# A change to a kernel

A Trainium2 kernel in Tile for eight cores. Each change is traced through the code before it is run; then its result is given, and at the end why.

## The inputs

From the reference program:

~~~python
kernel_name = 'mk_xattn_seq_d1_seqx_r4_9772ff'
~~~

The reference program's inputs, by name, type and shape, before any split over the cores:

~~~text
x: bfloat16 [16, 256, 256]
ctx_768: bfloat16 [16, 256, 192]
L0_xattn_ln1_g: bfloat16 [256]
L0_xattn_ln1_b: bfloat16 [256]
L0_xattn_ln2_g: bfloat16 [256]
L0_xattn_ln2_b: bfloat16 [256]
L0_xattn_ln3_g: bfloat16 [256]
L0_xattn_ln3_b: bfloat16 [256]
L0_xattn_sa_wq: bfloat16 [256, 1024]
L0_xattn_sa_wk: bfloat16 [256, 1024]
L0_xattn_sa_wv: bfloat16 [256, 1024]
L0_xattn_sa_wo: bfloat16 [1024, 256]
L0_xattn_sa_bo: bfloat16 [256]
L0_xattn_ca_wq: bfloat16 [256, 1024]
L0_xattn_ca_wk: bfloat16 [192, 1024]
L0_xattn_ca_wv: bfloat16 [192, 1024]
L0_xattn_ca_wo: bfloat16 [1024, 256]
L0_xattn_ca_bo: bfloat16 [256]
L0_xattn_ff_w1: bfloat16 [256, 2048]
L0_xattn_ff_b1: bfloat16 [2048]
L0_xattn_ff_w2: bfloat16 [1024, 256]
L0_xattn_ff_b2: bfloat16 [256]
~~~

## The kernel

This version passes the check below.

~~~python
from concourse import mybir
import concourse.bass as bass
from concourse.masks import make_identity
BF = mybir.dt.bfloat16
F32 = mybir.dt.float32
ALU = mybir.AluOpType
ACT = mybir.ActivationFunctionType
CORES = ("core_a", "core_b", "hbm")
P = 128
NB = 2
H = 16
EPS = 1e-5
NWARM = 10
def input_shard_spec():
    return {"x": (CORES, None, None), "ctx_768": (CORES, None, None)}
def kernel(tc, ins, outs):
    nc = tc.nc
    with (
        tc.sbuf_pool(name="const", bufs=1) as cst,
        tc.sbuf_pool(name="work", bufs=2) as wk,
        tc.psum_pool(name="psS", bufs=2) as psS,
        tc.psum_pool(name="psO", bufs=1) as psO,
        tc.psum_pool(name="psP", bufs=2) as psP,
        tc.manual_schedule(engines={mybir.EngineType.PE}),
    ):
        emit(tc, nc, ins, outs[0], cst, wk, psS, psO, psP)
def emit(tc, nc, ins, out, cst, wk, psS, psO, psP):
    g = lambda n: ins["L0_xattn_" + n]
    x = ins["x"]
    vec1 = cst.tile([4, 128], BF, name="vec1")
    vec2 = cst.tile([24, 128], BF, name="vec2")
    def loadv(t, r, n, k):
        nc.scalar.dma_start(out=t[r : r + k, :], in_=g(n)[:].rearrange("(c p) -> c p", p=128))
    xt = [cst.tile([P, 2, 256], BF, name=f"x{b}") for b in range(NB)]
    ct = [cst.tile([P, 2, 192], BF, name=f"c{b}") for b in range(NB)]
    def loadx(b):
        nc.sync.dma_start(out=xt[b][:], in_=x[b].rearrange("(p j) d -> p j d", j=2))
    def loadc(b):
        nc.sync.dma_start(out=ct[b][:], in_=ins["ctx_768"][b].rearrange("(p j) d -> p j d", j=2))
    def loadw(name, k, c, n):
        t = cst.tile([k, c, n], BF, name=name)
        nc.sync.dma_start(out=t[:], in_=g(name)[:, :].rearrange("(c k) n -> k c n", k=k))
        return t
    loadx(0)
    loadv(vec1, 0, "ln1_g", 2)
    loadv(vec1, 2, "ln1_b", 2)
    sa_wq = loadw("sa_wq", 128, 2, 1024)
    sa_wk = loadw("sa_wk", 128, 2, 1024)
    sa_wv = loadw("sa_wv", 128, 2, 1024)
    loadx(1)
    for i, n in enumerate(("ln2_g", "ln2_b", "ln3_g", "ln3_b")):
        loadv(vec2, 2 * i, n, 2)
    loadv(vec2, 8, "ff_b1", 16)
    sa_wo = loadw("sa_wo", 128, 8, 256)
    loadc(0)
    loadc(1)
    ca_wk = loadw("ca_wk", 96, 2, 1024)
    ca_wv = loadw("ca_wv", 96, 2, 1024)
    ca_wq = loadw("ca_wq", 128, 2, 1024)
    ca_wo = loadw("ca_wo", 128, 8, 256)
    ff_w1 = loadw("ff_w1", 128, 2, 2048)
    ff_w2 = loadw("ff_w2", 128, 8, 256)
    ident = cst.tile([P, P], BF, name="ident")
    make_identity(nc, ident[:])
    mhalf = cst.tile([P, 2], F32, name="mhalf")
    nc.gpsimd.memset(mhalf[:], -0.5)
    bias = {}
    for n in ("sa_bo", "ca_bo", "ff_b2"):
        t = cst.tile([P, 256], BF, name=n)
        nc.gpsimd.dma_start(out=t[:], in_=g(n)[:].unsqueeze(0).broadcast_to([P, 256]))
        bias[n] = t
    warm = cst.tile([P, 512], BF, name="warm")
    nc.vector.memset(warm[:], 0.0)
    for _ in range(NWARM):
        pw = psP.tile([P, 512], F32, name="pw", tag="pp")
        nc.tensor.matmul(pw[:], warm[:, :128], warm[:], start=True, stop=True)
    def vec_cols(t, n, name):
        pv = psP.tile([P, n], BF, name="pv", tag="pp")
        nc.tensor.transpose(pv[:], t[:], ident[:n, :n])
        c = cst.tile([P, n], F32, name=name)
        nc.vector.tensor_copy(c[:], pv[:])
        return c
    vcs = {}
    def lngb(i, c):
        t, o = (vcs[1], 0) if i == 0 else (vcs[2], 4 * (i - 1))
        return t[:, o + c : o + c + 1], t[:, o + 2 + c : o + 3 + c]
    def ln_stats(i, b, xin):
        st = wk.tile([P, 2, 6], F32, name="st")
        mv = wk.tile([P, 2, 2], F32, name="mv")
        ve = wk.tile([P, 2], F32, name="ve")
        rs = wk.tile([P, 2], F32, name="rs")
        z = wk.tile([P, 2, 256], BF, name="z")
        for j in range(2):
            nc.vector.bn_stats(st[:, j, :], xin[:, j, :])
            nc.vector.bn_aggr(mv[:, j, :], st[:, j, :])
        nc.gpsimd.tensor_scalar(ve[:], mv[:, :, 1], EPS, None, ALU.add)
        nc.gpsimd.tensor_tensor(rs[:], ve[:], mhalf[:], ALU.pow)
        for j in range(2):
            nc.vector.tensor_scalar(z[:, j, :], xin[:, j, :], mv[:, j, 0:1], rs[:, j : j + 1], ALU.subtract, ALU.mult)
        return z
    def ln_T(i, b, z):
        pt = psP.tile([P, 2, 256], BF, name="pt", tag="pp")
        for j in range(2):
            for c in range(2):
                nc.tensor.transpose(pt[:, c, j * 128 : (j + 1) * 128], z[:, j, c * 128 : (c + 1) * 128], ident[:])
        hT = cst.tile([P, 2, 256], BF, name=f"hT{i}{b}")
        for c in range(2):
            gc, bc = lngb(i, c)
            nc.vector.tensor_scalar(hT[:, c, :], pt[:, c, :], gc, bc, ALU.mult, ALU.add)
        return hT
    evi = [0]
    def evac(o, i):
        evi[0] += 1
        if evi[0] % 5 in (0, 2):
            nc.vector.tensor_copy(o, i)
        else:
            nc.scalar.copy(o, i)
    def unitT(w, hT, o, m2):
        ps = psP.tile([P, 2, 256], F32, name="ps", tag="pp")
        for mm in range(2):
            m = m2 * 2 + mm
            for c in range(2):
                nc.tensor.matmul(ps[:, mm, :], w[:, c, m * 128 : (m + 1) * 128], hT[:, c, :], start=c == 0, stop=c == 1)
        evac(o[:, m2 * 2 : m2 * 2 + 2, :], ps[:])
    def unitV(w, hT, o, kt, hf):
        ps = psP.tile([P, 8, 64], F32, name="ps", tag="pp")
        for c in range(2):
            nc.tensor.matmul(ps[:], hT[:, c, kt * 128 : (kt + 1) * 128], w[:, c, hf * 512 : (hf + 1) * 512], start=c == 0, stop=c == 1)
        evac(o[:, kt, hf * 8 : (hf + 1) * 8, 0:64], ps[:])
    def newv(name):
        o = cst.tile([P, 2, H, 65], BF, name=name)
        nc.gpsimd.memset(o[:, :, :, 64:65], 1.0)
        return o
    newq = lambda name: cst.tile([P, 8, 256], BF, name=name)
    T = {}
    for a in "sc":
        for b in range(NB):
            T["q", a, b] = newq(f"q{a}{b}")
            T["k", a, b] = newq(f"k{a}{b}")
            T["v", a, b] = newv(f"v{a}{b}")
            T["oT", a, b] = newq(f"oT{a}{b}")
    hT = {}
    cT = {}
    W = {("q", "s"): sa_wq, ("k", "s"): sa_wk, ("v", "s"): sa_wv, ("q", "c"): ca_wq, ("k", "c"): ca_wk, ("v", "c"): ca_wv}
    def src(t, a, b):
        if a == "s":
            return hT[0, b]
        return hT[1, b] if t == "q" else cT[b]
    def QK(t, a, b, u):
        return lambda: unitT(W[t, a], src(t, a, b), T[t, a, b], u)
    def V(a, b, kt, hf):
        return lambda: unitV(W["v", a], src("v", a, b), T["v", a, b], kt, hf)
    def tr_ctx(b):
        t = cst.tile([96, 2, 256], BF, name=f"cT{b}")
        pt = psP.tile([96, 2, 256], BF, name="pt", tag="pp")
        for j in range(2):
            for c in range(2):
                nc.tensor.transpose(pt[:, c, j * 128 : (j + 1) * 128], ct[b][:, j, c * 96 : (c + 1) * 96], ident[:])
        evac(t[:], pt[:])
        cT[b] = t
    def addbias(xin, b, name):
        o = cst.tile([P, 2, 256], F32, name=name)
        nc.gpsimd.tensor_tensor(o[:], xin[:], b[:].unsqueeze(1).broadcast_to([P, 2, 256]), ALU.add)
        return o
    res = {}
    zt = {}
    def outproj_half(a, b, qt):
        w = sa_wo if a == "s" else ca_wo
        if qt == 0:
            T["x", a, b] = cst.tile([P, 2, 256], F32, name=f"x{a}{b}")
        o = T["x", a, b]
        ps = psP.tile([P, 256], F32, name="ps", tag="pp")
        for c in range(8):
            nc.tensor.matmul(ps[:], T["oT", a, b][:, c, qt * 128 : (qt + 1) * 128], w[:, c, :], start=c == 0, stop=c == 7)
        nc.vector.tensor_tensor(o[:, qt, :], ps[:], res[a, b][:, qt, :], ALU.add)
        if qt == 1:
            i = 1 if a == "s" else 2
            zt[i, b] = ln_stats(i, b, o)
            res["c" if a == "s" else "f", b] = addbias(o, bias["ca_bo" if a == "s" else "ff_b2"], f"res{a}{b}")
    def OP(a, b, qt):
        return lambda: outproj_half(a, b, qt)
    def LNT(i, b):
        def f():
            hT[i, b] = ln_T(i, b, zt[i, b])
        return f
    groups = [(a, b, gi) for a in "sc" for b in range(NB) for gi in range(4)]
    ptiles = {}
    otile = {}
    def S(n):
        a, b, gi = groups[n]
        qT, kT = T["q", a, b], T["k", a, b]
        ss = []
        for i in range(2):
            hp = 2 * gi + i
            s = psS.tile([P, 2, 2, 256], F32, name="s")
            for kt in range(2):
                for j in range(2):
                    r = slice(64 * j, 64 * j + 64)
                    nc.tensor.matmul(s[:, j, kt, :], kT[r, hp, kt * 128 : (kt + 1) * 128], qT[r, hp, :], start=True, stop=True)
            ss.append(s)
        for i in range(2):
            p = wk.tile([P, 2, 2, 256], BF, name="p", bufs=4)
            nc.scalar.activation(p[:], ss[i][:], ACT.Exp, scale=0.125)
            ptiles[n, i] = p
    def AV(n):
        a, b, gi = groups[n]
        v = T["v", a, b]
        o = psO.tile([P, 2, 512], F32, name="o")
        otile[n] = o
        for i in range(2):
            p = ptiles[n, i]
            hp = 2 * gi + i
            ov = o[:, i, 0:260].rearrange("p (a b c) -> p a b c", a=2, b=2)
            for qt in range(2):
                for j in range(2):
                    for kt in range(2):
                        nc.tensor.matmul(ov[:, qt, j, :], p[:, j, kt, qt * 128 : (qt + 1) * 128], v[:, kt, 2 * hp + j, :], start=kt == 0, stop=kt == 1)
        ov = o[:, :, 0:260].rearrange("p i (a c) -> p i a c", a=4)
        rec = recs[:, n]
        nc.vector.reciprocal(rec[:], ov[:, :, :, 64:65])
        on = wk.tile([P, 2, 4, 64], BF, name="on", bufs=3)
        nc.vector.tensor_tensor(on[:], ov[:, :, :, 0:64], rec[:].broadcast_to([P, 2, 4, 64]), ALU.mult)
        ptiles[n] = on
    def TR(n):
        a, b, gi = groups[n]
        on = ptiles[n]
        pt = psP.tile([P, 2, 2, 128], BF, name="pt2", tag="pp")
        for i in range(2):
            for qt in range(2):
                nc.tensor.transpose(pt[:, i, qt, :], on[:, i, 2 * qt : 2 * qt + 2, :].rearrange("p a b -> p (a b)"), ident[:])
        nc.vector.tensor_copy(T["oT", a, b][:, 2 * gi : 2 * gi + 2, :], pt[:].rearrange("p i a b -> p i (a b)"))
    recs = cst.tile([P, 16, 2, 4, 1], F32, name="recs")
    fin = [[cst.tile([P, 256], BF, name=f"fin{b}{qt}") for qt in range(2)] for b in range(NB)]
    u = [cst.tile([P, 8, 256], BF, name=f"u{b}") for b in range(NB)]
    def FF1(b, m2):
        def f():
            s = psS.tile([P, 2, 2, 256], F32, name="s")
            h3 = hT[2, b]
            for i in range(2):
                m = 2 * m2 + i
                for t in (1, 0):
                    mm = m + 8 * t
                    for c in range(2):
                        nc.tensor.matmul(s[:, i, t, :], ff_w1[:, c, mm * 128 : (mm + 1) * 128], h3[:, c, :], start=c == 0, stop=c == 1)
            for i in range(2):
                m = 2 * m2 + i
                ge = wk.tile([P, 256], BF, name="ge", bufs=4)
                nc.scalar.activation(ge[:], s[:, i, 1, :], ACT.Gelu, bias=vcs[2][:, 16 + m : 17 + m])
                nc.vector.scalar_tensor_tensor(u[b][:, m, :], s[:, i, 0, :], vcs[2][:, 8 + m : 9 + m], ge[:], ALU.add, ALU.mult)
        return f
    def FF2(b, qt):
        def f():
            ps = psP.tile([P, 256], F32, name="ps", tag="pp")
            for c in range(8):
                nc.tensor.matmul(ps[:], u[b][:, c, qt * 128 : (qt + 1) * 128], ff_w2[:, c, :], start=c == 0, stop=c == 7)
            nc.vector.tensor_tensor(fin[b][qt][:], ps[:], res["f", b][:, qt, :], ALU.add)
        return f
    zt[0, 0] = ln_stats(0, 0, xt[0])
    vcs[1] = vec_cols(vec1, 4, "lnc1")
    hT[0, 0] = ln_T(0, 0, zt[0, 0])
    zt[0, 1] = ln_stats(0, 1, xt[1])
    for b in range(NB):
        res["s", b] = addbias(xt[b], bias["sa_bo"], f"xb{b}")
    def VEC2():
        vcs[2] = vec_cols(vec2, 24, "lnc2")
    CTX = lambda b: (lambda: tr_ctx(b))
    s0 = [QK("q", "s", 0, 0), QK("k", "s", 0, 0)]
    plan = {
        0: [QK("q", "s", 0, 1), QK("k", "s", 0, 1), V("s", 0, 0, 0), V("s", 0, 1, 0)],
        1: [QK("q", "s", 0, 2), QK("k", "s", 0, 2), V("s", 0, 0, 1), V("s", 0, 1, 1), LNT(0, 1)],
        2: [QK("q", "s", 0, 3), QK("k", "s", 0, 3), QK("q", "s", 1, 0), QK("k", "s", 1, 0)],
        3: [QK("q", "s", 1, 1), QK("k", "s", 1, 1), V("s", 1, 0, 0), V("s", 1, 1, 0)],
        4: [QK("q", "s", 1, 2), V("s", 1, 0, 1), QK("k", "s", 1, 2), VEC2, V("s", 1, 1, 1), OP("s", 0, 0), OP("s", 0, 1)],
        5: [QK("q", "s", 1, 3), QK("k", "s", 1, 3), CTX(0), QK("k", "c", 0, 0), V("c", 0, 0, 0)],
        6: [CTX(1), V("c", 0, 1, 0), LNT(1, 0), QK("k", "c", 0, 1), QK("q", "c", 0, 0)],
        7: [QK("q", "c", 0, 1), V("c", 0, 0, 1), V("c", 0, 1, 1), QK("k", "c", 0, 2)],
        8: [QK("q", "c", 0, 2), QK("k", "c", 0, 3), QK("q", "c", 0, 3), OP("s", 1, 0), OP("s", 1, 1)],
        9: [QK("k", "c", 1, 0), V("c", 1, 0, 0), V("c", 1, 1, 0)],
        10: [QK("k", "c", 1, 1), LNT(1, 1), QK("q", "c", 1, 0)],
        11: [QK("q", "c", 1, 1), QK("k", "c", 1, 2), V("c", 1, 0, 1)],
        12: [V("c", 1, 1, 1), QK("q", "c", 1, 2), QK("k", "c", 1, 3), OP("c", 0, 0), OP("c", 0, 1)],
        13: [QK("q", "c", 1, 3)],
        14: [LNT(2, 0)],
        15: [],
    }
    for f in s0:
        f()
    for n in range(16):
        S(n)
        fl = list(plan[n])
        if n == 0:
            for f in fl:
                f()
            continue
        k1 = max(0, min(1, len(fl) - 2))
        for f in fl[:k1]:
            f()
        AV(n - 1)
        for f in fl[k1 : k1 + 2]:
            f()
        TR(n - 1)
        for f in fl[k1 + 2 :]:
            f()
    groups8 = [list(range(8))]
    every = [[cst.tile([P, 8, 256], BF, name=f"ev{b}{qt}") for qt in range(2)] for b in range(NB)]
    with tc.collective(replica_groups=groups8, shared_outs=[every[b][qt][:] for b in range(NB) for qt in range(2)], sems=4) as cc:
        incs = {}
        def send(b, qt):
            e = every[b][qt]
            incs[b, qt] = cc.remote_dma_broadcast_einops(e[:], fin[b][qt][:], remote_sem=cc.sems[2 * b + qt], repeat="R p f -> S p R f")
        FF1(0, 0)()
        AV(15)
        FF1(0, 1)()
        TR(15)
        outproj_half("c", 1, 0)
        outproj_half("c", 1, 1)
        FF1(0, 2)()
        FF1(0, 3)()
        FF2(0, 0)()
        send(0, 0)
        FF2(0, 1)()
        send(0, 1)
        LNT(2, 1)()
        for m in range(4):
            FF1(1, m)()
        FF2(1, 0)()
        send(1, 0)
        FF2(1, 1)()
        send(1, 1)
        ov = out[:, :, :].rearrange("(r b) (p j) d -> b j p r d", b=2, j=2)
        for b in range(NB):
            for qt in range(2):
                cc.wait_inc(cc.sems[2 * b + qt], incs[b, qt], acquire=[every[b][qt][:]])
                nc.sync.dma_start(out=ov[b, qt], in_=every[b][qt][:])
~~~

## The check

Each version is built for the chip and then run in the instruction-level simulator with its race detector on. The run must end, and the outputs must be finite and agree with the reference within bounds. A version can fail by a data race, a semaphore race, a deadlock, NaN or inf, wrong values, a read of memory that it has not written, or a refusal by the build. The simulator fills memory that was never written with NaN and refuses most reads of bytes that still belong to an earlier tile. Tile gives a tile its slot at its first write; tiles of one tag take their slots in the order in which the code first writes them, while other ready work may be reordered; a deadlock over slots is found when the kernel is built.

## Change 1, to the kernel above

~~~diff
--- before.py
+++ after.py
@@ -10,7 +10,7 @@
 NB = 2
 H = 16
 EPS = 1e-5
-NWARM = 10
+NWARM = 13
 def input_shard_spec():
     return {"x": (CORES, None, None), "ctx_768": (CORES, None, None)}
 def kernel(tc, ins, outs):
@@ -21,7 +21,7 @@
         tc.psum_pool(name="psS", bufs=2) as psS,
         tc.psum_pool(name="psO", bufs=1) as psO,
         tc.psum_pool(name="psP", bufs=2) as psP,
-        tc.manual_schedule(engines={mybir.EngineType.PE}),
+        tc.manual_schedule(engines={mybir.EngineType.PE, mybir.EngineType.Pool, mybir.EngineType.SP}),
     ):
         emit(tc, nc, ins, outs[0], cst, wk, psS, psO, psP)
 def emit(tc, nc, ins, out, cst, wk, psS, psO, psP):
@@ -30,7 +30,7 @@
     vec1 = cst.tile([4, 128], BF, name="vec1")
     vec2 = cst.tile([24, 128], BF, name="vec2")
     def loadv(t, r, n, k):
-        nc.scalar.dma_start(out=t[r : r + k, :], in_=g(n)[:].rearrange("(c p) -> c p", p=128))
+        nc.sync.dma_start(out=t[r : r + k, :], in_=g(n)[:].rearrange("(c p) -> c p", p=128))
     xt = [cst.tile([P, 2, 256], BF, name=f"x{b}") for b in range(NB)]
     ct = [cst.tile([P, 2, 192], BF, name=f"c{b}") for b in range(NB)]
     def loadx(b):
@@ -41,17 +41,23 @@
         t = cst.tile([k, c, n], BF, name=name)
         nc.sync.dma_start(out=t[:], in_=g(name)[:, :].rearrange("(c k) n -> k c n", k=k))
         return t
-    loadx(0)
+    nc.scalar.dma_start(out=xt[0][:], in_=x[0].rearrange("(p j) d -> p j d", j=2))
     loadv(vec1, 0, "ln1_g", 2)
     loadv(vec1, 2, "ln1_b", 2)
-    sa_wq = loadw("sa_wq", 128, 2, 1024)
-    sa_wk = loadw("sa_wk", 128, 2, 1024)
-    sa_wv = loadw("sa_wv", 128, 2, 1024)
+    def loadw_cols(name, parts):
+        t = cst.tile([128, 2, 1024], BF, name=name)
+        w = 1024 // parts
+        for i in range(parts):
+            nc.sync.dma_start(out=t[:, :, i * w : (i + 1) * w], in_=g(name)[:, i * w : (i + 1) * w].rearrange("(c k) n -> k c n", k=128))
+        return t
+    sa_wq = loadw_cols("sa_wq", 2)
+    sa_wk = loadw_cols("sa_wk", 2)
+    sa_wv = loadw_cols("sa_wv", 1)
     loadx(1)
+    sa_wo = loadw("sa_wo", 128, 8, 256)
     for i, n in enumerate(("ln2_g", "ln2_b", "ln3_g", "ln3_b")):
         loadv(vec2, 2 * i, n, 2)
     loadv(vec2, 8, "ff_b1", 16)
-    sa_wo = loadw("sa_wo", 128, 8, 256)
     loadc(0)
     loadc(1)
     ca_wk = loadw("ca_wk", 96, 2, 1024)
@@ -62,13 +68,6 @@
     ff_w2 = loadw("ff_w2", 128, 8, 256)
     ident = cst.tile([P, P], BF, name="ident")
     make_identity(nc, ident[:])
-    mhalf = cst.tile([P, 2], F32, name="mhalf")
-    nc.gpsimd.memset(mhalf[:], -0.5)
-    bias = {}
-    for n in ("sa_bo", "ca_bo", "ff_b2"):
-        t = cst.tile([P, 256], BF, name=n)
-        nc.gpsimd.dma_start(out=t[:], in_=g(n)[:].unsqueeze(0).broadcast_to([P, 256]))
-        bias[n] = t
     warm = cst.tile([P, 512], BF, name="warm")
     nc.vector.memset(warm[:], 0.0)
     for _ in range(NWARM):
@@ -87,14 +86,12 @@
     def ln_stats(i, b, xin):
         st = wk.tile([P, 2, 6], F32, name="st")
         mv = wk.tile([P, 2, 2], F32, name="mv")
-        ve = wk.tile([P, 2], F32, name="ve")
         rs = wk.tile([P, 2], F32, name="rs")
         z = wk.tile([P, 2, 256], BF, name="z")
         for j in range(2):
             nc.vector.bn_stats(st[:, j, :], xin[:, j, :])
             nc.vector.bn_aggr(mv[:, j, :], st[:, j, :])
-        nc.gpsimd.tensor_scalar(ve[:], mv[:, :, 1], EPS, None, ALU.add)
-        nc.gpsimd.tensor_tensor(rs[:], ve[:], mhalf[:], ALU.pow)
+        nc.gpsimd.tensor_scalar(rs[:], mv[:, :, 1], EPS, -0.5, ALU.add, ALU.pow)
         for j in range(2):
             nc.vector.tensor_scalar(z[:, j, :], xin[:, j, :], mv[:, j, 0:1], rs[:, j : j + 1], ALU.subtract, ALU.mult)
         return z
@@ -257,6 +254,11 @@
         return f
     zt[0, 0] = ln_stats(0, 0, xt[0])
     vcs[1] = vec_cols(vec1, 4, "lnc1")
+    bias = {}
+    for n in ("sa_bo", "ca_bo", "ff_b2"):
+        t = cst.tile([P, 256], BF, name=n)
+        nc.gpsimd.dma_start(out=t[:], in_=g(n)[:].unsqueeze(0).broadcast_to([P, 256]))
+        bias[n] = t
     hT[0, 0] = ln_T(0, 0, zt[0, 0])
     zt[0, 1] = ln_stats(0, 1, xt[1])
     for b in range(NB):
~~~

### Trace

1. The diff, in order.
   - `NWARM` 10 to 13: three more warm matmuls on psP tag `pp`.
   - `manual_schedule` gains Pool and SP: those two engines keep the written order.
   - `loadv` moves from `nc.scalar` to `nc.sync`; it writes `vec1` [4,128] and `vec2` [24,128].
   - `loadx(0)` becomes an inline `nc.scalar.dma_start` into `xt[0]`.
   - `loadw_cols` loads `sa_wq` and `sa_wk` in two column halves, `sa_wv` in one.
   - `sa_wo` is loaded before the `vec2` loads.
   - `mhalf` and its memset go; the `bias` dict and its three Pool DMAs move below `vec_cols(vec1, ...)`.
   - `ln_stats` loses `ve`; one `gpsimd.tensor_scalar` with add and pow writes `rs`.

2. Warm matmuls. `pw` is [128,512] F32, 2048 bytes, one bank, with two slots for `pp`. Trips 0, 1, 2 take slots 0, 1, 0; trip 12, the last, takes slot 0. Each is `start=True, stop=True`, so each clears and overwrites its own bank. Nobody reads `pw`, so each slot is released by its matmul. The next `pp` tile is `pv` in `vec_cols`, written by the PE transpose in written order, and it takes slot 1 instead of following trip 9. Does an odd count upset anything? Slots are assigned on release, not by parity, and PE stays in program order, so slot parity carries no meaning.

3. `xt[0]`. Is the new line the same transfer? The old `loadx(0)` was `out=xt[b][:], in_=x[b].rearrange("(p j) d -> p j d", j=2)`; the new one has b=0 with the same rearrange, and only the issuing queue differs. Its readers, `bn_stats(st[:, j, :], xin[:, j, :])`, the z `tensor_scalar` and `addbias(xt[b], ...)`, depend on it through Tile's access tracking, which makes the semaphores. SP and ACT both issue HWDGE transfers, with no cast and no accumulate, so the queue is legal. `loadx(1)` still fills `xt[1]`. Closed.

4. `loadv` on SP. Rows of `vec1`: 0:2 and 2:4, total 4. Rows of `vec2`: 0:2, 2:4, 4:6, 6:8, then 8:24, total 24. All rows are written before `nc.tensor.transpose(pv[:], t[:], ident[:n, :n])` reads them. The slices are disjoint and the transpose waits for each writer, so several DMAs in flight do no harm.

5. `loadw_cols` by hand. parts=2 gives w=512: i=0 writes `t[:, :, 0:512]` from `g(name)[:, 0:512]`, and i=1 writes 512:1024. The source half is [256,512] and the rearrange `(c k) n -> k c n` with k=128 gives [128,2,512], matching the target. parts=1 gives w=1024, the whole tile. The old layout was [k, c, n] with the same split, so `w[:, c, m * 128 : (m + 1) * 128]` in `unitT` finds the same values. m=3 ends at 512 and m=4 begins there, so no weight slice straddles the halves; m=7 ends at 1024. `unitV` takes 0:512 and 512:1024 of the single load. Could a consumer read the second half early? m=4 reads bytes written by DMA i=1, and the tile access history holds that write, so it gains a wait. The names `sa_wq` to `sa_wv` stay distinct, giving distinct tags in the bufs=1 pool.

6. `sa_wo` earlier: a constant tile first read in `outproj_half`, planned at n=4. Only SP issue order changes.

7. `bias` later. Who touches it before its new definition? `addbias(xt[b], bias["sa_bo"], ...)` runs in the loop after the new block. `outproj_half` names `bias` as a closure variable, and its first call is through `plan[4]`, executed later. Nothing between the old and new places calls either. The name binds in time, and the DMA writes each [128,256] tile before `gpsimd.tensor_tensor` reads it through a tracked dependency. `mhalf` had one reader, the removed `tensor_tensor`, and `ve` likewise.

8. The fused op. Arguments follow the order used on the vector engine in the same function: out, in, scalar1, scalar2, op0, op1. Thus `rs = (mv[:, :, 1] + EPS) ** -0.5`. The old path computed `ve = mv+EPS`, then `ve ** mhalf` with mhalf −0.5: the same value. Shapes are [128,2] on both sides, F32, in SBUF; no PSUM operand goes to Pool. Pow already ran on this engine as a `tensor_tensor` op, and add with immediates already ran as a `tensor_scalar`. Does the base stay positive? Variance is at least 0, plus 1e-5, so no NaN. The two-operation immediate form with pow on this engine is new; the Trainium skill does not say anything against it, and the signature is the one already used.

9. Pool in written order. The list: `make_identity`; then the `newv` memsets, four of them; `ln_stats(0,0)`'s op; the three bias DMAs; `ln_stats(0,1)`'s op; two `addbias`; then per `outproj_half` with qt==1 one stats op and one `addbias`; and, from where its block opens, before the last `outproj_half`, whatever the collective puts there. Can a head-of-queue wait form a cycle? Each Pool instruction waits only on work earlier in the program, for example the stats op on DVE `bn_aggr`, the first two `addbias` on the loads of their inputs, the later ones on the DVE add. DVE's z op waits on Pool's `rs`, later in the text. PE waits in the same textual order. `rs` and `mv` have two slots: the third call, `ln_stats(1, 0, ...)`, reuses the first's slot after `zt[0,0]` is written by DVE, which needs nothing from a later Pool op. Every edge points forward, so no cycle forms. The removed `ve` also takes away one Pool-to-Pool dependency; `rs` has no Pool reader.

10. SP in written order. All loads target bufs=1 tiles with one writing phase, so none waits on a slot. Then come the four `cc.wait_inc` and store pairs, (0,0) to (1,1), the same order as the sends. If the waits sit on SP they come after every load, and no send needs a later load. The engine of sends and waits is not printed, but in either place each `send` precedes the wait on its `cc.sems[2 * b + qt]`. Four semaphores serve four transfers, unaltered, so no increment can meet another's wait.

11. Space: `ve` and `mhalf` vanish and no tile is added, so SBUF use falls; PSUM is untouched.

12. Weighing. No race, stale read or cycle was found. The riskiest new access is the fused Pool `tensor_scalar(rs[:], mv[:, :, 1], EPS, -0.5, ALU.add, ALU.pow)`; its operand order is confirmed by the z line, and its sole reader, the z op, follows under Tile's dependency. The remaining doubt is the pinned Pool and SP orders around the collective, where the printed order runs forward throughout. The forecast is that it passes.

Verdict before the run: it passes the check (chance of passing: 85 in 100).

### Result

The version was refused by the build.

~~~text
AssertionError: tensor_scalar on nc.gpsimd: op0=add and op1=pow must each be one of bypass, add, subtract, mult, max, min, is_equal, is_gt, is_ge, is_le, is_lt, the Pool engine's TENSOR_SCALAR op set (neuron-cc: NCC_IXCG966 "Instruction engine check failed (Pool)"; a bit-vector op pair is a Vector-engine-only form there, NCC_IBIR766). not_equal and the bit-vector ops run on nc.vector.tensor_scalar; divide, pow, mod and abs_max on neither engine's tensor_scalar
~~~

## Trying a fix

The build refuses a `tensor_scalar on nc.gpsimd` with `op0=add and op1=pow`. The only such instruction is the line in `ln_stats` that writes `rs[:]` from `mv[:, :, 1]`, `EPS` and -0.5. The message's Pool set holds add but not pow, and it rules out pow in the `tensor_scalar` of both engines, so moving the line to `nc.vector` would not help. Step 8 took the add immediate and the `tensor_tensor` pow, each accepted before, as support for the pair in one `tensor_scalar`. The fusion set off the refusal. A repair has to compute the same power by an accepted form: the add as `tensor_scalar` into `ve`, then `tensor_tensor` pow with `mhalf`, whose memset must return. No other printed `tensor_scalar` uses pow.

~~~diff
--- before.py
+++ after.py
@@ -69,4 +69,6 @@
     ident = cst.tile([P, P], BF, name="ident")
     make_identity(nc, ident[:])
+    mhalf = cst.tile([P, 2], F32, name="mhalf")
+    nc.gpsimd.memset(mhalf[:], -0.5)
     warm = cst.tile([P, 512], BF, name="warm")
     nc.vector.memset(warm[:], 0.0)
@@ -87,4 +89,5 @@
         st = wk.tile([P, 2, 6], F32, name="st")
         mv = wk.tile([P, 2, 2], F32, name="mv")
+        ve = wk.tile([P, 2], F32, name="ve")
         rs = wk.tile([P, 2], F32, name="rs")
         z = wk.tile([P, 2, 256], BF, name="z")
@@ -92,5 +95,6 @@
             nc.vector.bn_stats(st[:, j, :], xin[:, j, :])
             nc.vector.bn_aggr(mv[:, j, :], st[:, j, :])
-        nc.gpsimd.tensor_scalar(rs[:], mv[:, :, 1], EPS, -0.5, ALU.add, ALU.pow)
+        nc.gpsimd.tensor_scalar(ve[:], mv[:, :, 1], EPS, None, ALU.add)
+        nc.gpsimd.tensor_tensor(rs[:], ve[:], mhalf[:], ALU.pow)
         for j in range(2):
             nc.vector.tensor_scalar(z[:, j, :], xin[:, j, :], mv[:, j, 0:1], rs[:, j : j + 1], ALU.subtract, ALU.mult)
~~~

Both Pool instructions are the forms that the passing kernel built. `mhalf` is filled before its first reader in the pinned Pool order, and `ve` is read right after its write. The two small tiles were already in the passing kernel, so space is no new concern. The refusal may have hidden a fault in the pinned Pool and SP orders, around the later bias loads or the collective, but their printed order runs forward. That leaves a small doubt. Chance of passing: 90 in 100.

The patched version passed the check.

The run confirms that pow in the Pool `tensor_scalar` was the fault and that no second fault stood behind it in the check; it was not run on a chip. The patch cures the fault. It gives up the fused instruction and the removal of `ve` and `mhalf`, and keeps the rest of the change. The add could also stand on `nc.vector`, whose `tensor_scalar` the message bars from pow, not from add.

## Why change 1 failed

The rule comes from the build's message: each operation of a `tensor_scalar` is checked against the set that this instruction accepts on its engine. What protected these lines before the change was the form: the power stood in a Pool `tensor_tensor`, which the build accepted.

On a chip. The build refuses this version, so no program exists and nothing reaches a chip.

The trace in hindsight. Step 8 failed. From the argument order of the z line and from two separate instructions that had been accepted it concluded that the fused pair was legal: "the signature is the one already used". The signature says nothing of the permitted operations, and the step took the absence of a known objection for permission. Step 12 picked this very line as the riskiest access and closed it by operand order.

The printed code gave a hint, though not the rule itself: the kernel before the change kept a whole tile `mhalf` of −0.5 and a separate `ve` for a `tensor_tensor` pow, although a `tensor_scalar` with two operations stood in the z line just below.

Step 10 left open that the waits might sit on SP; `cc.wait_inc` by default executes nothing and holds no engine, so it is the stores, which read the acquired buffers, that wait for the counts.

To carry over. When a change puts an operation into a `tensor_scalar`, fused or alone, check each of its operations against the set that this instruction accepts on its engine; `pow` passing in a Pool `tensor_tensor` does not carry over.
